# A change to a kernel

A Trainium2 kernel in raw Bass. Each change is traced through the code before it is run; then its result is given, and at the end why.

## The inputs

From the reference program:

~~~python
kernel_name = 'mk_audio_tower_d1_tok_aud1d1024_r4_db41bc'
~~~

The reference program's inputs, by name, type and shape:

~~~text
x: float32 [16, 2048]
L0_tok_W_h: float32 [32, 1024]
L0_tok_b_h: float32 [1024]
L0_tok_W_o: float32 [1024, 256]
L0_tok_b_o: float32 [256]
L0_tok_W_r: float32 [32, 256]
L0_tok_b_r: float32 [256]
L0_attn_ln_gamma: float32 [256]
L0_attn_ln_beta: float32 [256]
L0_attn_W_qkv: float32 [256, 768]
L0_attn_b_qkv: float32 [768]
L0_attn_W_proj: float32 [256, 256]
L0_attn_b_proj: float32 [256]
L0_ffn_clip_x: float32 [1]
L0_ffn_clip_down: float32 [1]
L0_ffn_w_gate: float32 [704, 256]
L0_ffn_w_up: float32 [704, 256]
L0_ffn_w_down: float32 [256, 704]
~~~

## The kernel

This version passes the check below. Parts that the changes do not touch are left out, as marked.

~~~python
from contextlib import ExitStack
import concourse.bass as bass
from concourse import mybir
F32 = mybir.dt.float32
F32R = mybir.dt.float32r
BF16 = mybir.dt.bfloat16
ALU = mybir.AluOpType
ACT = mybir.ActivationFunctionType
AX = mybir.AxisListType
P = 128
# ... lines 11 to 16 stand in the diff
    eng.wait_ge(sem, 1)
def ge(eng, sem, n):
    if not isinstance(n, int) or n > 0:
        eng.wait_ge(sem, n)
def audio_tower(nc, x, W_h, b_h, W_o, b_o, W_r, b_r, ln_gamma, ln_beta, W_qkv, b_qkv, W_proj, b_proj,
                clip_x, clip_down, w_gate, w_up, w_down, out):
    NB, L = x.shape
    NTOK, D = out.shape[1], out.shape[2]
    TL = L // NTOK
    DIN, MID = W_h.shape
    FF = w_gate.shape[0]
# ... lines 28 to 33 stand in the diff
    KC = D // P
    FC = -(-FF // P)
    FL = FF - (FC - 1) * P
    FP = FC * P
    V1 = DH + 1
    WIN = 4 * DH
    BH = 64 // DH
    NCOL = MC + 2 * KC + 4
    assert NTOK == P and DIN == 32 and TL == 16 and D == 2 * P and H == 16 and GT == 512 and NB == 16
    with ExitStack() as ctx:
# ... lines 44 to 46 left out
        def sem(name):
            return ctx.enter_context(nc.semaphore(name))
        bank = [ctx.enter_context(nc.psum_tensor(f"bank{i}", [P, 512], F32)) for i in range(8)]
        ident = sb("ident", [P, P])
        ident_bf = sb("ident_bf", [P, P], BF16)
        ones = sb("ones", [P, P])
        head_mask = sb("head_mask", [P, BH])
        minus_half = sb("minus_half", [P, GB])
        h = sb("h", [P, NB, D])
        bo_row = sb("bo_row", [P, D])
        br_row = sb("br_row", [P, D])
        bp_row = sb("bp_row", [P, D])
        wp = sb("wp", [P, KC, D])
        wg_q = sb("wg_q", [P, 2 * FC, D], BF16)
        wd_q = sb("wd_q", [P, KC, FP], BF16)
        wg_T = sb("wg_T", [P, KC, 2, FP], BF16)
        wd_T = sb("wd_T", [P, FC, D], BF16)
        w_max = sb("w_max", [P, 2 * FC + KC])
        w_scale = sb("w_scale", [P, 2 * FC + KC])
        w_inv = sb("w_inv", [P, 2 * FC + KC])
        wd_diag = sb("wd_diag", [P, KC, P])
        down_scale = sb("down_scale", [P, D])
        clips = sb("clips", [1, 2])
        clip_sig = sb("clip_sig", [1, 2])
        stats = sb("stats", [P, 6])
        mv = sb("mv", [P, GB, 2])
        var2 = sb("var2", [P, GB])
        rstd = sb("rstd", [P, GB])
# ... lines 75 to 79 left out
        gu_scale = sb("gu_scale", [P, 2, FC])
        out_scale = sb("out_scale", [P, D])
        def at(offset, name, shape, dt=F32):
            n = mybir.dt.size(dt)
            for s in shape[1:]:
                n *= s
            return nc.alloc_sbuf_tensor_at(name, shape, dt, offset=offset), offset + (n + 31) // 32 * 32
        base = (nc.sbuf_base + 31) // 32 * 32
        qk_all, o = at(base, "qk_all", [P, 4, NB * NTOK])
# ... lines 89 to 97 stand in the diff
        cols_raw, o = at(o, "cols_raw", [NCOL, P])
        cols, o = at(o, "cols", [P, NCOL])
        bh = cols[:, 0:MC]
        gamma = cols[:, MC:MC + KC]
        beta = cols[:, MC + KC:MC + 2 * KC]
        bqk_raw = cols[:, MC + 2 * KC:NCOL]
        wo_hi, o = at(o, "wo_hi", [P, MC, D], F32R)
        wo_lo, o = at(o, "wo_lo", [P, MC, D], F32R)
        wq_hi, o = at(o, "wq_hi", [P, KC, 3 * D], F32R)
        wq_lo, o = at(o, "wq_lo", [P, KC, 3 * D], F32R)
        beta_wide, o = at(o, "beta_wide", [P, KC, P])
# ... lines 109 to 140 stand in the diff
        row_sum, o = at(o, "row_sum", [P, H])
# ... lines 142 to 152 stand in the diff
        xq_T, o = at(o, "xq_T", [P, KC, NB * NTOK], BF16)
        sg = [None, None]
        hq = [None, None]
        y = [None, None]
        for i in range(2):
            sg[i], o = at(o, f"sg{i}", [P, GT])
            hq[i], o = at(o, f"hq{i}", [P, FC, GT], BF16)
            y[i], o = at(o, f"y{i}", [P, GB, D])
        hi_f, o = at(o, "hi_f", [P, FC, GT])
# ... lines 162 to 168 stand in the diff
        ld_wo = sem("ld_wo")
        ld_wq = sem("ld_wq")
        ld_wp = sem("ld_wp")
        ld_ffn = sem("ld_ffn")
        ld_clip = sem("ld_clip")
        zeroed = sem("zeroed")
# ... lines 175 to 177 left out
        xm_all_done = sem("xm_all_done")
        w_split = sem("w_split")
        bias_ready = sem("bias_ready")
        bias_done = sem("bias_done")
# ... lines 182 to 184 left out
        xm_done = sem("xm_done")
        hid_ready = sem("hid_ready")
        silu_done = sem("silu_done")
        hi_done = sem("hi_done")
        lo_vec = sem("lo_vec")
        lo_pool = sem("lo_pool")
        wo_done = sem("wo_done")
        h_done = sem("h_done")
        st_done = sem("st_done")
        mv_done = sem("mv_done")
        var_done = sem("var_done")
        rstd_done = sem("rstd_done")
        xn_done = sem("xn_done")
        xnT_ready = sem("xnT_ready")
        xTh_done = sem("xTh_done")
        xTl_done = sem("xTl_done")
        qkv_ready = sem("qkv_ready")
# ... lines 202 to 207 stand in the diff
        qk_hi_done = sem("qk_hi_done")
        qk_lo_done = sem("qk_lo_done")
        km_done = sem("km_done")
# ... lines 211 to 249 left out
        y_done = sem("y_done")
        st_out = [sem("st_out0"), sem("st_out1")]
        def row(v):
# ... lines 253 to 284 stand in the diff
            def store(g, p):
                sp.wait_ge(y_done, GB * (g + 1))
                sp.dma_start(out[bass.ds(g * GB, GB), :, :].rearrange("b n d -> n b d"), y[p][:])\
                    .then_inc(st_out[p], 16)
            with sp.Fori(0, NG // 2) as i:
                store(2 * i, 0)
                store(2 * i + 1, 1)
            for p in range(2):
                sp.wait_ge(st_out[p], 16 * (NG // 2))
        @block.scalar
        def _(act):
# ... lines 296 to 300 left out
            act.dma_start(wo_raw[:], W_o.rearrange("(m p) n -> p m n", p=P)).then_inc(ld_wo, 16)
            act.dma_start(bo_row[:], row(b_o)).then_inc(ld_wo, 16)
            act.dma_start(br_row[:], row(b_r)).then_inc(ld_wo, 16)
            act.dma_start(clips[:, 0:1], clip_x.rearrange("(a d) -> a d", a=1)).then_inc(ld_clip, 16)
            act.dma_start(clips[:, 1:2], clip_down.rearrange("(a d) -> a d", a=1)).then_inc(ld_clip, 16)
            act.wait_ge(ld_clip, 32)
            act.activation(clip_sig[:], clips[:], ACT.Sigmoid).then_inc(sig_done, 1)
            for i in range(NG):
# ... lines 309 to 348 stand in the diff
                act.activation(prob[:, u, :, :], prob[:, u, :, :], ACT.Exp, scale=SCALE).then_inc(exp_done, 1)
            def prob_out(b, u):
                t = 4 * b + u
                act.wait_ge(pT_ready, t + 1)
                ge(act, pv_done, t - 3)
                act.activation(prob_T[:, u, :], bank[4 + u % 2][:], ACT.Copy).then_inc(pT_done, 1)
            def cx_out(b):
                act.wait_ge(cxT_ready, b + 1)
                ge(act, proj_done, b)
                act.activation(flat(cx_T[:]), bank[7][:, 0:D], ACT.Copy).then_inc(cxT_done, 1)
            def attend(b, first=False, last=False):
# ... lines 360 to 407 left out
            def h_round(g):
                ge(act, hi_c_done, g)
                act.activation(hi_f[:], hT[:, :, bass.ds(g * GT, GT)], ACT.Copy, bias=MAGIC, scale=qsc[:, 1, 1:2])\
                    .then_inc(hi_f_done, 1)
            h_round(0)
            with act.Fori(1, NG) as g:
                h_round(g)
        @block.gpsimd
        def _(pool):
            pool.memset(ident[:], 0.0).then_inc(consts, 1)
            pool.memset(ones[:], 1.0).then_inc(consts, 1)
# ... lines 419 to 424 stand in the diff
            pool.wait_ge(consts, 8)
            pool.tensor_copy(ident_bf[:], ident[:]).then_inc(consts, 1)
            pool.wait_ge(ld_wq, 32)
            pool.wait_ge(cols_done, 1)
            for k in range(KC):
                pool.tensor_scalar(beta_wide[:, k, :], ones[:], beta[:, k:k + 1], 1.0, ALU.mult, ALU.mult)\
# ... lines 431 to 455 stand in the diff
                pool.wait_ge(ld_att[p], 16 * (turn + 1))
                pool.tensor_tensor(h[:, b, :], h[:, b, :], bp_row[:], ALU.add).then_inc(hb_done, 1)
                q, k = (qk[p][:, i:i + KC, :] for i in (0, KC))
                pool.tensor_scalar(qk_hi[p][:], q, 1.0, 1.0, ALU.mult, ALU.mult).then_inc(qk_hi_done, 1)
                pool.tensor_scalar(k_hi[p][:], k, 1.0, 1.0, ALU.mult, ALU.mult).then_inc(qk_hi_done, 1)
                pool.wait_ge(qk_hi_done, 2 * b + 2)
                pool.tensor_tensor(qk_lo[p][:, KC:2 * KC, :], k, k_hi[p][:].bitcast(F32), ALU.subtract)\
                    .then_inc(qk_lo_done, 1)
                pool.wait_ge(qk_lo_done, 2 * b + 1)
                pool.tensor_tensor(qk_lo[p][:, 0:KC, :], q, qk_hi[p][:].bitcast(F32), ALU.subtract)\
                    .then_inc(qk_lo_done, 1)
                for m in range(BH):
                    for km, raw in ((km_hi, k_hi[p][:]), (km_lo, qk_lo[p][:, KC:2 * KC, :])):
                        pool.tensor_scalar(km[p][:, :, m, :], raw.bitcast(F32), head_mask[:, m:m + 1], 1.0,
                                           ALU.mult, ALU.mult).then_inc(km_done, 1)
            def root(b, p):
                pool.wait_ge(var2_done, b + 1)
                ge(pool, xn2_done, b - 1)
                pool.tensor_tensor(rstd[:, p:p + 1], var2[:, p:p + 1], minus_half[:, 0:1], ALU.pow)\
# ... lines 475 to 481 stand in the diff
            for b in range(1, 4):
                row_parts(b + 2, b % 2, (b + 2) // 2)
                root(b - 1, 1 - b % 2)
            with pool.Fori(2, NB // 2 - 1) as i:
# ... lines 486 to 489 left out
            for b in range(NB - 3, NB):
                root(b, b % 2)
            def add_stream(g, p):
                for b in range(GB):
                    pool.wait_ge(y_mul, GB * g + b + 1)
                    pool.tensor_tensor(y[p][:, b, :], y[p][:, b, :], h[:, g * GB + b, :], ALU.add).then_inc(y_done, 1)
            with pool.Fori(0, NG // 2) as i:
# ... lines 497 to 499 left out
        def _(dve):
            dve.wait_ge(ld_x, 16)
            for s in (0, 2):
                dve.tensor_copy(x_stack[:, :, s, 0:TL], x_all[:]).then_inc(x_split, 1)
            for s in (1, 3):
                dve.wait_ge(x_split, s // 2 + 1)
                dve.tensor_tensor(x_stack[:, :, s, 0:TL], x_all[:], x_stack[:, :, s - 1, 0:TL].bitcast(F32),
# ... lines 507 to 522 stand in the diff
                ins = dve.tensor_scalar(wq_hi[:, k, :], wq_raw[:, k, :], gamma[:, k:k + 1], None, ALU.mult)
                ins.then_inc(wq_step, 1)
            for k in range(KC):
                dve.wait_ge(wq_step, k + 1)
                ins = dve.scalar_tensor_tensor(wq_lo[:, k, :], wq_raw[:, k, :], gamma[:, k:k + 1],
# ... lines 528 to 595 stand in the diff
                                  AX.X, ALU.max, apply_absolute_value=True).then_inc(wq_step, 1)
                dve.tensor_reduce(w_max[0:FL, (t + 1) * FC - 1:(t + 1) * FC], wg_raw[0:FL, (t + 1) * FC - 1, :],
                                  AX.X, ALU.max, apply_absolute_value=True).then_inc(wq_step, 1)
            dve.tensor_reduce(w_max[:, 2 * FC:], wd_raw[:, :, 0:FF], AX.X, ALU.max, apply_absolute_value=True)\
                .then_inc(wq_step, 1)
            dve.wait_ge(wq_step, KC + 6)
            dve.tensor_scalar(w_scale[:], w_max[:], 1.0 / QMAX, None, ALU.mult).then_inc(wq_step, 1)
            dve.wait_ge(wq_step, KC + 7)
            dve.reciprocal(w_inv[:], w_scale[:]).then_inc(wq_step, 1)
# ... lines 605 to 617 stand in the diff
                dve.wait_ge(scores_ready, 2 * b + u // 2 + 1)
                dve.tensor_reduce(row_max[:, u, :], s, AX.X, ALU.max).then_inc(max_done, 1)
                ge(dve, pT_ready, t - 3)
                dve.wait_ge(max_done, t + 1)
                dve.tensor_tensor(prob[:, u, :, :], s, row_max[:, u, :].rearrange("p (n a) -> p n a", a=1)
                                  .broadcast_to([P, BH, NTOK]), ALU.subtract).then_inc(sub_done, 1)
            def context(b):
                dve.wait_ge(pv_done, 4 * b + 4)
                c = bank[6][:, 0:H * V1].rearrange("p (h d) -> p h d", h=H)
                dve.tensor_scalar_max(row_sum[:].rearrange("p (h a) -> p h a", a=1), c[:, :, DH:V1], 1e-12)\
# ... lines 628 to 632 left out
                dve.tensor_tensor(cx[:], c[:, :, 0:DH], row_rcp[:].rearrange("p (h a) -> p h a", a=1)
                                  .broadcast_to([P, H, DH]), ALU.mult).then_inc(cx_done, 1)
            def stream2(b, p):
                dve.wait_ge(proj_done, b + 1)
                dve.wait_ge(hb_done, b + 1)
                dve.tensor_tensor(h[:, b, :], bank[7][:, D:2 * D], h[:, b, :], ALU.add).then_inc(h2_done, 1)
# ... lines 639 to 725 left out
            def h_quantise(g, p):
# ... lines 727 to 731 left out
                dve.tensor_scalar(hq[p][:], hi_c[:], QMAX, None, ALU.min).then_inc(hq_done, 1)
            def scale_out(g, p, k):
                for b in range(GB):
                    dve.wait_ge(down_ready, GB * g + b + 1)
                    ge(dve, st_out[p], 16 * k)
                    dve.tensor_tensor(y[p][:, b, :], bank[b][:, 0:D], out_scale[:], ALU.mult).then_inc(y_mul, 1)
            h_quantise(0, 0)
            h_quantise(1, 1)
            for g in range(NG):
                scale_out(g, g % 2, g // 2)
                if g + 2 < NG:
                    h_quantise(g + 2, g % 2)
        @block.tensor
        def _(pe):
            pe.wait_ge(x_split, 4)
            pe.wait_ge(consts, 8)
            for i in range(NG):
                for b in range(GB):
                    ins = pe.transpose(bank[2 + i][:, b * P:(b + 1) * P],
                                       x_stack[:, i * GB + b, :, :].bitcast(F32).rearrange("p s t -> p (s t)"), ident[:])
# ... lines 752 to 852 stand in the diff
                    pe.wait_ge(km_done, 2 * BH * (b + 1))
                for i, (q, k) in enumerate(((qk_hi[p][:, c], km_hi[p]), (qk_hi[p][:, c], km_lo[p]),
                                            (qk_lo[p][:, c], km_hi[p]))):
                    for r in range(2):
                        rows = slice(64 * r, 64 * (r + 1))
                        ins = pe.matmul(bank[2 * c + r][:], q[rows, :],
                                        k[rows, c, :, :].rearrange("p m t -> p (m t)"), start=(i == 0), stop=(i == 2))
                ins.then_inc(scores_ready, 1)
            def turn(b, u):
# ... lines 862 to 864 left out
                for n in range(BH):
                    ins = pe.transpose(bank[4 + u % 2][:, n * P:(n + 1) * P], prob[:, u, n, :], ident[:])
                ins.then_inc(pT_ready, 1)
            def weigh(b, u):
# ... lines 869 to 871 left out
                for n in range(BH):
                    head = BH * u + n
                    ins = pe.matmul(bank[6][:, head * V1:head * V1 + WIN], prob_T[:, u, n * P:(n + 1) * P],
                                    v_flat[:, bass.ds(b * H * V1 + head * V1, WIN)], start=True, stop=True)
                ins.then_inc(pv_done, 1)
            def turn_context(b):
                pe.wait_ge(cx_done, b + 1)
                ge(pe, h2_done, b)
                for k in range(KC):
                    ins = pe.transpose(bank[7][:, k * P:(k + 1) * P],
# ... lines 882 to 985 left out
~~~

## The check

Each version is built for the chip and then run in the instruction-level simulator with its race detector on. The run must end, and the outputs must be finite and agree with the reference within bounds. A version can fail by a data race, a semaphore race, a deadlock, NaN or inf, wrong values, a read of memory that it has not written, or a refusal by the build. The simulator fills memory that was never written with NaN and refuses most reads of bytes that still belong to an earlier tile.

## Change 1, to the kernel above

~~~diff
--- before.py
+++ after.py
@@ -11,6 +11,7 @@
 MAGIC = 12582912.0
 QMAX = 127.0
 EPS = 1e-5
+TB = 2
 GB = 4
 LO_ON_VECTOR = (2, 5, 7)
 def met(eng, sem):
@@ -28,6 +29,8 @@
     DH = 16
     H = D // DH
     SCALE = float(DH) ** -0.5
+    TG = NB // TB
+    TT = TB * NTOK
     NG = NB // GB
     GT = GB * NTOK
     MC = MID // P
@@ -89,9 +92,18 @@
         v_flat, o = at(o, "v_flat", [P, NB * H * V1 + WIN - V1])
         v_all = v_flat[:, 0:NB * H * V1].rearrange("p (b h d) -> p b h d", b=NB, h=H)
         end_a = o
-        x_all, o = at(end_a, "x_all", [P, NB, TL])
+        hid_hi = [None, None]
+        hid_lo = [None, None]
+        pair_at = [end_a, None, None]
+        for i in range(2):
+            hid_hi[i], o = at(pair_at[i], f"hid_hi{i}", [P, MC, TT], F32R)
+            hid_lo[i], pair_at[i + 1] = at(o, f"hid_lo{i}", [P, MC, TT], F32R)
+        rest = pair_at[2]
+        x_all, o = at(rest, "x_all", [P, NB, TL])
         xm_all, o = at(o, "xm_all", [P, NB * NTOK], F32R)
-        xm, o = at(o, "xm", [P, GT], F32R)
+        xm = [None, None]
+        for i in range(2):
+            xm[i], o = at(o, f"xm{i}", [P, TT], F32R)
         wh, o = at(o, "wh", [P, MID], F32R)
         wr, o = at(o, "wr", [P, D], F32R)
         wr_raw, o = at(o, "wr_raw", [P, D])
@@ -109,32 +121,35 @@
         bqk, o = at(o, "bqk", [P, 4])
         bv_raw, o = at(o, "bv_raw", [P, D])
         bv_row, o = at(o, "bv_row", [P, D])
-        hid, o = at(o, "hid", [P, MC, GT])
-        hid_hi, o = at(o, "hid_hi", [P, MC, GT], F32R)
-        hid_lo, after_lo = at(o, "hid_lo", [P, MC, GT], F32R)
-        wo_raw, o = at(o, "wo_raw", [P, MC, D])
+        hid, o = at(o, "hid", [P, MC, TT])
+        xn, o = at(o, "xn", [P, TB, D])
+        xT_hi, o = at(o, "xT_hi", [P, KC, TT], F32R)
+        xT_lo, o = at(o, "xT_lo", [P, KC, TT], F32R)
+        wg_raw, o = at(o, "wg_raw", [P, 2 * FC, D])
+        wd_raw, o = at(o, "wd_raw", [P, KC, FP])
+        assert o <= nc.sbuf_usable_end, (o, nc.sbuf_usable_end)
+        x_stack, o = at(pair_at[1], "x_stack", [P, NB, 4, DIN], F32R)
+        wh_raw, o = at(o, "wh_raw", [P, MID])
+        assert o <= pair_at[2]
+        wo_raw, o = at(end_a - P * 64 - P * 48, "wo_raw", [P, MC, D])
         wq_raw, o = at(o, "wq_raw", [P, KC, 3 * D])
-        xn, o = at(after_lo, "xn", [P, GB, D])
-        xT_hi, o = at(o, "xT_hi", [P, KC, GT], F32R)
-        xT_lo, end_b = at(o, "xT_lo", [P, KC, GT], F32R)
-        x_stack, o = at(after_lo, "x_stack", [P, NB, 4, DIN], F32R)
-        wh_raw, o = at(o, "wh_raw", [P, MID])
-        assert o <= end_b and end_b <= nc.sbuf_usable_end, (end_b, nc.sbuf_usable_end)
-        xn2, o = at(end_a, "xn2", [P, NB, D])
-        end_xn2 = o
+        assert o <= end_a
         qk = [None, None]
+        k_hi = [None, None]
         qk_hi = [None, None]
-        k_hi = [None, None]
         qk_lo = [None, None]
         km_hi = [None, None]
         km_lo = [None, None]
         for i in range(2):
-            qk[i], o = at(o, f"qk{i}", [P, 2 * KC, NTOK])
+            qk[i], o = at(pair_at[i], f"qk{i}", [P, 2 * KC, NTOK])
             k_hi[i], o = at(o, f"k_hi{i}", [P, KC, NTOK], F32R)
             qk_hi[i], o = at(o, f"qk_hi{i}", [P, KC, NTOK], F32R)
             qk_lo[i], o = at(o, f"qk_lo{i}", [P, 2 * KC, NTOK], F32R)
             km_hi[i], o = at(o, f"km_hi{i}", [P, KC, BH, NTOK], F32R)
             km_lo[i], o = at(o, f"km_lo{i}", [P, KC, BH, NTOK], F32R)
+            assert o <= pair_at[i + 1]
+        xn2, o = at(rest, "xn2", [P, NB, D])
+        end_xn2 = o
         prob, o = at(o, "prob", [P, 4, BH, NTOK])
         prob_T, o = at(o, "prob_T", [P, 4, BH * NTOK])
         row_max, o = at(o, "row_max", [P, 4, BH])
@@ -142,11 +157,9 @@
         row_rcp, o = at(o, "row_rcp", [P, H])
         cx, o = at(o, "cx", [P, H, DH])
         cx_T, o = at(o, "cx_T", [P, KC, NTOK])
-        wg_raw, o = at(o, "wg_raw", [P, 2 * FC, D])
-        wd_raw, o = at(o, "wd_raw", [P, KC, FP])
         assert o <= nc.sbuf_usable_end
         hT, o = at(base, "hT", [P, FC, NB * NTOK])
-        assert o <= end_a
+        assert o <= rest
         xi_f, o = at(end_xn2, "xi_f", [P, GB, D])
         xi_c, o = at(o, "xi_c", [P, GB, D], BF16)
         xi, o = at(o, "xi", [P, GB, D], BF16)
@@ -162,7 +175,8 @@
         hi_c, o = at(o, "hi_c", [P, FC, GT], BF16)
         assert o <= nc.sbuf_usable_end
         ld_x = sem("ld_x")
-        ld_w1 = sem("ld_w1")
+        ld_wh = sem("ld_wh")
+        ld_wr = sem("ld_wr")
         ld_cols = sem("ld_cols")
         cols_ready = sem("cols_ready")
         cols_done = sem("cols_done")
@@ -202,6 +216,8 @@
         qk_done = sem("qk_done")
         v_done = sem("v_done")
         wq_step = sem("wq_step")
+        w_round = sem("w_round")
+        w_int = sem("w_int")
         wT_ready = sem("wT_ready")
         wT_done = sem("wT_done")
         ld_att = [sem("ld_att0"), sem("ld_att1")]
@@ -253,32 +269,38 @@
             return v.rearrange("(a d) -> a d", a=1).broadcast_to([P, v.shape[0]])
         def flat(ap):
             return ap.rearrange("p a b -> p (a b)")
+        HALF = MC // 2
         LO_POOL = [m for m in range(MC) if m not in LO_ON_VECTOR]
+        WS_INV = KC + 8
         NV, NP_ = len(LO_ON_VECTOR), len(LO_POOL)
         block = ctx.enter_context(nc.Block())
         @block.sync
         def _(sp):
             sp.dma_start(x_all[:], x.rearrange("b (n t) -> n b t", t=TL)).then_inc(ld_x, 16)
             for i in range(4):
-                sp.dma_start(wh_raw[DIN * i:DIN * (i + 1), :], W_h).then_inc(ld_w1, 16)
-                sp.dma_start(wr_raw[DIN * i:DIN * (i + 1), :], W_r).then_inc(ld_w1, 16)
+                sp.dma_start(wh_raw[DIN * i:DIN * (i + 1), :], W_h).then_inc(ld_wh, 16)
+            for i in range(4):
+                sp.dma_start(wr_raw[DIN * i:DIN * (i + 1), :], W_r).then_inc(ld_wr, 16)
             sp.dma_start(wq_raw[:], W_qkv.rearrange("(k p) n -> p k n", p=P)).then_inc(ld_wq, 16)
             sp.dma_start(bv_raw[:], row(b_qkv[2 * D:3 * D])).then_inc(ld_wq, 16)
-            sp.dma_start(bp_row[:], row(b_proj)).then_inc(ld_wp, 16)
-            sp.dma_start(wp[:], W_proj.rearrange("(k p) n -> p k n", p=P)).then_inc(ld_wp, 16)
-            sp.wait_ge(qk_done, 4 * NG)
-            sp.wait_ge(v_done, 2 * NG)
-            sp.wait_ge(zeroed, 1)
             for t, w in enumerate((w_gate, w_up)):
                 sp.dma_start(wg_raw[:, t * FC:(t + 1) * FC - 1, :],
                              w[0:(FC - 1) * P, :].rearrange("(c p) d -> p c d", p=P)).then_inc(ld_ffn, 16)
+            sp.wait_ge(zeroed, 2)
+            for t, w in enumerate((w_gate, w_up)):
                 sp.dma_start(wg_raw[0:FL, (t + 1) * FC - 1, :], w[(FC - 1) * P:FF, :]).then_inc(ld_ffn, 16)
             sp.dma_start(wd_raw[:, :, 0:FF], w_down.rearrange("(k p) f -> p k f", p=P)).then_inc(ld_ffn, 16)
+            sp.dma_start(bp_row[:], row(b_proj)).then_inc(ld_wp, 16)
+            sp.dma_start(wp[:], W_proj.rearrange("(k p) n -> p k n", p=P)).then_inc(ld_wp, 16)
             def load(b, p):
                 ge(sp, km_done, 2 * BH * (b - 1))
                 sp.dma_start(qk[p][:], qk_all[:, :, bass.ds(b * NTOK, NTOK)]).then_inc(ld_att[p], 16)
+            sp.wait_ge(qk_done, 4)
+            sp.wait_ge(wo_done, NB - TB)
             load(0, 0)
+            sp.wait_ge(wo_done, NB)
             load(1, 1)
+            sp.wait_ge(qk_done, 4 * TG)
             with sp.Fori(1, NB // 2) as i:
                 load(2 * i, 0)
                 load(2 * i + 1, 1)
@@ -309,40 +331,58 @@
                 act.wait_ge(xT_ready, i + 1)
                 act.activation(xm_all[:, i * GT:(i + 1) * GT], bank[2 + i][:], ACT.Copy).then_inc(xm_all_done, 1)
             act.wait_ge(cols_done, 1)
-            def hidden(g):
-                ge(act, wo_done, GB * g)
-                ge(act, xm_all_done, g + 1)
-                act.activation(xm[:], xm_all[:, bass.ds(g * GT, GT)], ACT.Copy).then_inc(xm_done, 1)
-                for m in range(MC):
+            def silus(g, ms):
+                for m in ms:
                     act.wait_ge(hid_ready, MC * g + m + 1)
                     if m in LO_ON_VECTOR:
                         ge(act, lo_vec, NV * (g - 1) + LO_ON_VECTOR.index(m) + 1)
                     else:
                         ge(act, lo_pool, NP_ * (g - 1) + LO_POOL.index(m) + 1)
-                    act.activation(hid[:, m, :], bank[m % 2][:], ACT.Silu, bias=bh[:, m:m + 1]).then_inc(silu_done, 1)
+                    act.activation(hid[:, m, :], bank[m % 2][:, 0:TT], ACT.Silu, bias=bh[:, m:m + 1])\
+                        .then_inc(silu_done, 1)
+            def tokens(g, p):
+                ge(act, wo_done, TB * (g - 1))
+                act.activation(xm[p][:], xm_all[:, bass.ds(g * TT, TT)], ACT.Copy).then_inc(xm_done, 1)
+            def xT_out(g):
+                act.wait_ge(xnT_ready, g + 1)
+                act.activation(flat(xT_hi[:]), bank[4][:], ACT.Copy).then_inc(xTh_done, 1)
             def qk_out(g):
-                for k in range(KC):
-                    act.wait_ge(xnT_ready, KC * g + k + 1)
-                    act.activation(xT_hi[:, k, :], bank[4 + k][:], ACT.Copy).then_inc(xTh_done, 1)
                 for j in range(4):
-                    act.wait_ge(qkv_ready, 6 * g + j + 1)
-                    act.activation(qk_all[:, j, bass.ds(g * GT, GT)], bank[6 + j % 2][:], ACT.Identity,
+                    act.wait_ge(qkv_ready, 5 * g + j + 1)
+                    act.activation(qk_all[:, j, bass.ds(g * TT, TT)], bank[5 + j % 2][:, 0:TT], ACT.Identity,
                                    bias=bqk[:, j:j + 1]).then_inc(qk_done, 1)
-            hidden(0)
+            def step(g, p, first=False):
+                silus(g + 1, range(HALF))
+                tokens(g + 1, 1 - p)
+                if not first:
+                    xT_out(g - 1)
+                silus(g + 1, range(HALF, MC))
+                if not first:
+                    qk_out(g - 1)
+            silus(0, range(MC))
+            tokens(0, 0)
+            step(0, 0, first=True)
             act.wait_ge(bias_done, 2)
-            with act.Fori(1, NG) as g:
-                hidden(g)
-                qk_out(g - 1)
-            qk_out(NG - 1)
+            with act.Fori(1, TG - 2, 2) as g:
+                step(g, 1)
+                step(g + 1, 0)
             flat_g = wg_T[:].rearrange("p k t f -> p (k t f)")
             flat_d = flat(wd_T[:])
-            for i in range(5):
+            def w_out(i):
                 act.wait_ge(wT_ready, i + 1)
                 n = 1024 if i != 4 else 512
                 dst = flat_g[:, 1024 * i:1024 * i + n] if i < 3 else flat_d[:, 1024 * (i - 3):1024 * (i - 3) + n]
-                act.activation(dst, bank[i][:].bitcast(BF16)[:, 0:n], ACT.Copy).then_inc(wT_done, 1)
+                act.activation(dst, bank[i % 2][:].bitcast(BF16)[:, 0:n], ACT.Copy).then_inc(wT_done, 1)
+            for i in range(3):
+                w_out(i)
+            xT_out(TG - 2)
+            for i in range(3, 5):
+                w_out(i)
             act.wait_ge(wT_ready, 6)
-            act.activation(down_scale[:], bank[5][:, 0:D], ACT.Copy).then_inc(wT_done, 1)
+            act.activation(down_scale[:], bank[1][:, 0:D], ACT.Copy).then_inc(wT_done, 1)
+            qk_out(TG - 2)
+            xT_out(TG - 1)
+            qk_out(TG - 1)
             def exps(b, u):
                 t = 4 * b + u
                 act.wait_ge(sub_done, t + 1)
@@ -419,6 +459,8 @@
             pool.memset(minus_half[:], -0.5).then_inc(consts, 1)
             for s in range(4):
                 pool.memset(x_stack[:, :, s, TL:DIN].bitcast(F32), 1.0 - s % 2).then_inc(consts, 1)
+            pool.memset(wg_raw[:].rearrange("p (t c) d -> p t c d", t=2)[:, :, FC - 1, :], 0.0).then_inc(zeroed, 1)
+            pool.memset(wd_raw[:, :, FF:FP], 0.0).then_inc(zeroed, 1)
             pool.wait_ge(consts, 1)
             pool.affine_select(out=ident[:], in_=ident[:], compare_op=ALU.not_equal, fill=1.0, base=0,
                                pattern=[[-1, P]], channel_multiplier=1).then_inc(consts, 1)
@@ -431,25 +473,36 @@
                     .then_inc(beta_done, 1)
             pool.wait_ge(ld_wo, 48)
             pool.tensor_tensor(bo_row[:], bo_row[:], br_row[:], ALU.add).then_inc(orow_done, 1)
-            def token(g):
-                for m in LO_POOL:
-                    pool.wait_ge(hi_done, MC * g + m + 1)
-                    pool.tensor_tensor(hid_lo[:, m, :], hid[:, m, :], hid_hi[:, m, :].bitcast(F32), ALU.subtract)\
-                        .then_inc(lo_pool, 1)
-                for b in range(GB):
-                    pool.wait_ge(var_done, GB * g + b + 1)
-                    ge(pool, xn_done, GB * (g - 1) + b + 1)
-                    pool.tensor_tensor(rstd[:, b:b + 1], var2[:, b:b + 1], minus_half[:, 0:1], ALU.pow)\
-                        .then_inc(rstd_done, 1)
-            pool.wait_ge(w_split, 7)
-            pool.wait_ge(bias_ready, 2)
-            token(0)
-            with pool.Fori(1, NG) as g:
-                token(g)
-            pool.wait_ge(qk_done, 4 * NG)
-            pool.wait_ge(v_done, 2 * NG)
-            pool.memset(wg_raw[:].rearrange("p (t c) d -> p t c d", t=2)[:, :, FC - 1, :], 0.0).then_inc(zeroed, 1)
-            pool.memset(wd_raw[:, :, FF:FP], 0.0).then_inc(zeroed, 1)
+            def lows(g, ms, p):
+                for m in ms:
+                    if m in LO_POOL:
+                        pool.wait_ge(hi_done, MC * g + m + 1)
+                        pool.tensor_tensor(hid_lo[p][:, m, :], hid[:, m, :], hid_hi[p][:, m, :].bitcast(F32),
+                                           ALU.subtract).then_inc(lo_pool, 1)
+            def token_root(g, b):
+                pool.wait_ge(var_done, TB * g + b + 1)
+                ge(pool, xn_done, TB * (g - 1) + b + 1)
+                pool.tensor_tensor(rstd[:, b:b + 1], var2[:, b:b + 1], minus_half[:, 0:1], ALU.pow)\
+                    .then_inc(rstd_done, 1)
+            def step(g, p):
+                lows(g + 1, range(HALF), 1 - p)
+                token_root(g, 0)
+                lows(g + 1, range(HALF, MC), 1 - p)
+                token_root(g, 1)
+            lows(0, range(MC), 0)
+            step(0, 0)
+            pool.wait_ge(wq_step, WS_INV)
+            for c in range(2 * FC):
+                pool.tensor_scalar(wg_raw[:, c, :], wg_raw[:, c, :], w_inv[:, c:c + 1], MAGIC, ALU.mult, ALU.add)\
+                    .then_inc(w_round, 1)
+            for k in range(KC):
+                pool.tensor_scalar(wd_raw[:, k, :], wd_raw[:, k, :], w_inv[:, 2 * FC + k:2 * FC + k + 1], MAGIC,
+                                   ALU.mult, ALU.add).then_inc(w_round, 1)
+            with pool.Fori(1, TG - 2, 2) as g:
+                step(g, 1)
+                step(g + 1, 0)
+            token_root(TG - 1, 0)
+            token_root(TG - 1, 1)
             def row_parts(b, p, turn):
                 met(pool, consts)
                 ge(pool, scores_ready, 2 * b - 2)
@@ -475,7 +528,7 @@
                     .then_inc(rstd2_done, 1)
             pool.wait_ge(ld_wp, 32)
             pool.wait_ge(xn_done, NB)
-            pool.wait_ge(qk_done, 4 * NG)
+            pool.wait_ge(wo_done, NB)
             row_parts(0, 0, 0)
             row_parts(1, 1, 0)
             row_parts(2, 0, 1)
@@ -507,16 +560,63 @@
                                   ALU.subtract).then_inc(x_split, 1)
             dve.wait_ge(cols_ready, 1)
             dve.tensor_copy(cols[:], bank[6][:, 0:NCOL]).then_inc(cols_done, 1)
-            dve.wait_ge(ld_w1, 128)
-            dve.tensor_copy(wh[:], wh_raw[:]).then_inc(w_split, 1)
-            dve.tensor_copy(wr[:], wr_raw[:]).then_inc(w_split, 1)
-            dve.wait_ge(w_split, 2)
-            for w, raw in ((wh, wh_raw), (wr, wr_raw)):
+            for i, (ld, w, raw) in enumerate(((ld_wh, wh, wh_raw), (ld_wr, wr, wr_raw))):
+                dve.wait_ge(ld, 64)
+                dve.tensor_copy(w[:], raw[:]).then_inc(w_split, 1)
+                dve.wait_ge(w_split, 2 * i + 1)
                 dve.tensor_tensor(w[64:P, :], raw[64:P, :], w[64:P, :].bitcast(F32), ALU.subtract).then_inc(w_split, 1)
             dve.wait_ge(ld_wo, 48)
             dve.tensor_copy(wo_hi[:], wo_raw[:]).then_inc(w_split, 1)
             dve.wait_ge(w_split, 5)
             dve.tensor_tensor(wo_lo[:], wo_raw[:], wo_hi[:].bitcast(F32), ALU.subtract).then_inc(w_split, 1)
+            def split(g, ms, p):
+                for m in ms:
+                    dve.wait_ge(silu_done, MC * g + m + 1)
+                    ge(dve, wo_done, TB * (g - 1))
+                    dve.tensor_copy(hid_hi[p][:, m, :], hid[:, m, :]).then_inc(hi_done, 1)
+                    if m in LO_ON_VECTOR:
+                        dve.wait_ge(hi_done, MC * g + m + 1)
+                        dve.tensor_tensor(hid_lo[p][:, m, :], hid[:, m, :], hid_hi[p][:, m, :].bitcast(F32),
+                                          ALU.subtract).then_inc(lo_vec, 1)
+            def xT_rest(g):
+                dve.wait_ge(xTh_done, g + 1)
+                dve.tensor_tensor(flat(xT_lo[:]), bank[4][:], flat(xT_hi[:]).bitcast(F32), ALU.subtract)\
+                    .then_inc(xTl_done, 1)
+            def v_out(g):
+                dve.wait_ge(qkv_ready, 5 * g + 5)
+                dve.tensor_tensor(v_all[:, bass.ds(g * TB, TB), :, 0:DH],
+                                  bank[7][:].rearrange("p (b h d) -> p b h d", b=TB, h=H),
+                                  bv_row[:].rearrange("p (a h d) -> p a h d", a=1, h=H).broadcast_to([P, TB, H, DH]),
+                                  ALU.add).then_inc(v_done, 1)
+            def normalise(g, b):
+                dve.wait_ge(rstd_done, TB * g + b + 1)
+                ge(dve, xnT_ready, g)
+                dve.tensor_scalar(xn[:, b, :], h[:, g * TB + b, :], mv[:, b, 0:1], rstd[:, b:b + 1],
+                                  ALU.subtract, ALU.mult).then_inc(xn_done, 1)
+            def stream(g, b):
+                n = TB * g + b + 1
+                dve.wait_ge(wo_done, n)
+                ge(dve, xn_done, n - TB)
+                dve.tensor_tensor(h[:, g * TB + b, :], bank[2 + b][:, 0:D], bo_row[:], ALU.add).then_inc(h_done, 1)
+                met(dve, cols_done)
+                dve.wait_ge(h_done, n)
+                dve.bn_stats(stats[:], h[:, g * TB + b, :]).then_inc(st_done, 1)
+                met(dve, cols_done)
+                dve.wait_ge(st_done, n)
+                dve.bn_aggr(mv[:, b, :], stats[:]).then_inc(mv_done, 1)
+                dve.wait_ge(mv_done, n)
+                dve.tensor_scalar(var2[:, b:b + 1], mv[:, b, 1:2], 1.0 + EPS, EPS * EPS, ALU.mult, ALU.add)\
+                    .then_inc(var_done, 1)
+            def step(g, p):
+                split(g + 1, range(HALF), 1 - p)
+                stream(g, 0)
+                xT_rest(g - 1)
+                split(g + 1, range(HALF, MC), 1 - p)
+                normalise(g, 0)
+                stream(g, 1)
+                normalise(g, 1)
+                v_out(g - 1)
+            split(0, range(MC), 0)
             dve.wait_ge(ld_wq, 32)
             dve.wait_ge(cols_done, 1)
             for k in range(KC):
@@ -528,68 +628,27 @@
                                                wq_hi[:, k, :].bitcast(F32), ALU.mult, ALU.subtract)
             ins.then_inc(w_split, 1)
             dve.wait_ge(bias_ready, 2)
-            dve.tensor_tensor(bqk[:], bank[0][:, 0:4], bqk_raw[:], ALU.add).then_inc(bias_done, 1)
-            dve.tensor_tensor(bv_row[:], bank[1][:, 0:D], bv_raw[:], ALU.add).then_inc(bias_done, 1)
+            dve.tensor_tensor(bqk[:], bank[6][:, 0:4], bqk_raw[:], ALU.add).then_inc(bias_done, 1)
+            dve.tensor_tensor(bv_row[:], bank[7][:, 0:D], bv_raw[:], ALU.add).then_inc(bias_done, 1)
             dve.wait_ge(consts, 8)
             for m in range(BH):
                 dve.tensor_reduce(head_mask[:, m:m + 1],
                                   ident[:].rearrange("p (j m d) -> p m j d", m=BH, d=DH)[:, m, :, :],
                                   AX.XY, ALU.add).then_inc(bias_done, 1)
-            dve.memset(v_all[:, :, :, DH:V1], 1.0).then_inc(bias_done, 1)
+            dve.wait_ge(w_split, 7)
+            dve.memset(v_all[:, :, :, DH:V1], 1.0).then_inc(v_done, 1)
             dve.memset(v_flat[:, NB * H * V1:], 0.0).then_inc(bias_done, 1)
-            dve.wait_ge(bias_done, 4 + BH)
-            def split(g):
-                for m in range(MC):
-                    dve.wait_ge(silu_done, MC * g + m + 1)
-                    ge(dve, wo_done, GB * g)
-                    dve.tensor_copy(hid_hi[:, m, :], hid[:, m, :]).then_inc(hi_done, 1)
-                    if m in LO_ON_VECTOR:
-                        dve.wait_ge(hi_done, MC * g + m + 1)
-                        dve.tensor_tensor(hid_lo[:, m, :], hid[:, m, :], hid_hi[:, m, :].bitcast(F32), ALU.subtract)\
-                            .then_inc(lo_vec, 1)
-            def qkv_out(g):
-                for k in range(KC):
-                    dve.wait_ge(xTh_done, KC * g + k + 1)
-                    dve.tensor_tensor(xT_lo[:, k, :], bank[4 + k][:], xT_hi[:, k, :].bitcast(F32), ALU.subtract)\
-                        .then_inc(xTl_done, 1)
-                for i in range(2):
-                    dve.wait_ge(qkv_ready, 6 * g + 4 + i + 1)
-                    dve.tensor_tensor(v_all[:, bass.ds(g * GB + 2 * i, 2), :, 0:DH],
-                                      bank[6 + i][:].rearrange("p (b h d) -> p b h d", b=2, h=H),
-                                      bv_row[:].rearrange("p (a h d) -> p a h d", a=1, h=H).broadcast_to([P, 2, H, DH]),
-                                      ALU.add).then_inc(v_done, 1)
-            def normalise(g, b):
-                dve.wait_ge(rstd_done, GB * g + b + 1)
-                ge(dve, xnT_ready, KC * g)
-                dve.tensor_scalar(xn[:, b, :], h[:, g * GB + b, :], mv[:, b, 0:1], rstd[:, b:b + 1],
-                                  ALU.subtract, ALU.mult).then_inc(xn_done, 1)
-            def stream(g):
-                for b in range(GB):
-                    dve.wait_ge(wo_done, GB * g + b + 1)
-                    dve.tensor_tensor(h[:, g * GB + b, :], bank[2 + b % 2][:, 0:D], bo_row[:], ALU.add).then_inc(h_done, 1)
-                    met(dve, cols_done)
-                    dve.wait_ge(h_done, GB * g + b + 1)
-                    dve.bn_stats(stats[:], h[:, g * GB + b, :]).then_inc(st_done, 1)
-                    met(dve, cols_done)
-                    dve.wait_ge(st_done, GB * g + b + 1)
-                    dve.bn_aggr(mv[:, b, :], stats[:]).then_inc(mv_done, 1)
-                    dve.wait_ge(mv_done, GB * g + b + 1)
-                    dve.tensor_scalar(var2[:, b:b + 1], mv[:, b, 1:2], 1.0 + EPS, EPS * EPS, ALU.mult, ALU.add)\
-                        .then_inc(var_done, 1)
-                    if b:
-                        normalise(g, b - 1)
-                normalise(g, GB - 1)
+            dve.wait_ge(bias_done, 3 + BH)
+            dve.wait_ge(v_done, 1)
+            split(1, range(HALF), 1)
             dve.wait_ge(orow_done, 1)
-            split(0)
-            stream(0)
-            with dve.Fori(1, NG) as g:
-                split(g)
-                qkv_out(g - 1)
-                stream(g)
-            qkv_out(NG - 1)
+            stream(0, 0)
+            split(1, range(HALF, MC), 1)
+            normalise(0, 0)
+            stream(0, 1)
+            normalise(0, 1)
+            dve.memset(w_max[:], QMAX).then_inc(wq_step, 1)
             dve.wait_ge(ld_ffn, 80)
-            dve.wait_ge(zeroed, 2)
-            dve.memset(w_max[:], QMAX).then_inc(wq_step, 1)
             dve.wait_ge(wq_step, KC + 1)
             for t in range(2):
                 dve.tensor_reduce(w_max[:, t * FC:(t + 1) * FC - 1], wg_raw[:, t * FC:(t + 1) * FC - 1, :],
@@ -605,13 +664,20 @@
             for k in range(KC):
                 dve.tensor_scalar(wd_diag[:, k, :], ident[:], w_scale[:, 2 * FC + k:2 * FC + k + 1], None, ALU.mult)\
                     .then_inc(wq_step, 1)
-            dve.wait_ge(wq_step, KC + 8)
-            for raw, lo, n, w in ((wg_raw, 0, 2 * FC, D), (wd_raw, 2 * FC, KC, FP)):
-                dve.tensor_tensor(raw[:], raw[:], w_inv[:, lo:lo + n].rearrange("p (c a) -> p c a", a=1)
-                                  .broadcast_to([P, n, w]), ALU.mult).then_inc(wq_step, 1)
-            for i, (raw, q) in enumerate(((wg_raw, wg_q), (wd_raw, wd_q))):
-                dve.wait_ge(wq_step, KC + 11 + i)
-                dve.tensor_scalar(q[:], raw[:], MAGIC, MAGIC, ALU.add, ALU.subtract).then_inc(wq_step, 1)
+            with dve.Fori(1, TG - 2, 2) as g:
+                step(g, 1)
+                step(g + 1, 0)
+            dve.wait_ge(w_round, 2 * FC + KC)
+            dve.tensor_scalar(wg_q[:], wg_raw[:], MAGIC, None, ALU.subtract).then_inc(w_int, 1)
+            dve.tensor_scalar(wd_q[:], wd_raw[:], MAGIC, None, ALU.subtract).then_inc(w_int, 1)
+            stream(TG - 1, 0)
+            xT_rest(TG - 2)
+            normalise(TG - 1, 0)
+            stream(TG - 1, 1)
+            normalise(TG - 1, 1)
+            v_out(TG - 2)
+            xT_rest(TG - 1)
+            v_out(TG - 1)
             def soften(b, u):
                 t = 4 * b + u
                 s = bank[u][:].rearrange("p (n k) -> p n k", n=BH)
@@ -752,101 +818,127 @@
                 ins.then_inc(xT_ready, 1)
             pe.wait_ge(ld_cols, 64)
             pe.transpose(bank[6][:, 0:NCOL], cols_raw[:], ident[0:NCOL, 0:NCOL]).then_inc(cols_ready, 1)
+            def hidden(g, m):
+                ge(pe, silu_done, MC * g + m - 1)
+                pe.matmul(bank[m % 2][:, 0:TT], wh[:, m * P:(m + 1) * P], xm_all[:, bass.ds(g * TT, TT)],
+                          start=True, stop=True).then_inc(hid_ready, 1)
+            def token_out(g, b, p, ahead=True):
+                o, tok = bank[2 + b][:, 0:D], slice(b * P, (b + 1) * P)
+                if b == 0:
+                    pe.wait_ge(xm_done, g + 1)
+                ge(pe, h_done, TB * (g - 1) + b + 1)
+                pe.matmul(o, xm[p][:, tok], wr[:], start=True, stop=False)
+                for m in range(MC):
+                    if b == 0:
+                        pe.wait_ge(hi_done, MC * g + m + 1)
+                    pe.matmul(o, hid_hi[p][:, m, tok], wo_hi[:, m, :], start=False, stop=False)
+                    pe.matmul(o, hid_hi[p][:, m, tok], wo_lo[:, m, :], start=False, stop=False)
+                    if ahead and m in (1, 4, 7):
+                        hidden(g + 1, HALF * b + m // 3)
+                for m in range(MC):
+                    if b == 0 and m in LO_ON_VECTOR:
+                        pe.wait_ge(lo_vec, NV * g + LO_ON_VECTOR.index(m) + 1)
+                    elif b == 0:
+                        pe.wait_ge(lo_pool, NP_ * g + LO_POOL.index(m) + 1)
+                    ins = pe.matmul(o, hid_lo[p][:, m, tok], wo_hi[:, m, :], start=False, stop=(m == MC - 1))
+                    if m == MC - 1:
+                        ins.then_inc(wo_done, 1)
+                    if ahead and m == 5:
+                        hidden(g + 1, HALF * b + 3)
+            def turn_stream(g):
+                pe.wait_ge(xn_done, TB * (g + 1))
+                for k in range(KC):
+                    for b in range(TB):
+                        i = k * TB + b
+                        ins = pe.transpose(bank[4][:, i * P:(i + 1) * P], xn[:, b, k * P:(k + 1) * P], ident[:])
+                ins.then_inc(xnT_ready, 1)
+            def qkv(g):
+                pe.wait_ge(xTh_done, g + 1)
+                for j in range(4):
+                    if j >= 2:
+                        pe.wait_ge(qk_done, 4 * g + j - 1)
+                    cols = slice(j * P, (j + 1) * P)
+                    o = bank[5 + j % 2][:, 0:TT]
+                    for k in range(KC):
+                        pe.matmul(o, wq_hi[:, k, cols], xT_hi[:, k, :], start=(k == 0), stop=False)
+                        pe.matmul(o, wq_lo[:, k, cols], xT_hi[:, k, :], start=False, stop=False)
+                    if j == 0:
+                        pe.wait_ge(xTl_done, g + 1)
+                    for k in range(KC):
+                        ins = pe.matmul(o, wq_hi[:, k, cols], xT_lo[:, k, :], start=False, stop=(k == KC - 1))
+                    ins.then_inc(qkv_ready, 1)
+                pe.wait_ge(v_done, g + 1)
+                for b in range(TB):
+                    o, tok = bank[7][:, b * D:(b + 1) * D], slice(b * P, (b + 1) * P)
+                    n = 0
+                    for k in range(KC):
+                        for xa, wa in ((xT_hi, wq_hi), (xT_hi, wq_lo), (xT_lo, wq_hi)):
+                            ins = pe.matmul(o, xa[:, k, tok], wa[:, k, 2 * D:3 * D], start=(n == 0), stop=(n == 5))
+                            n += 1
+                ins.then_inc(qkv_ready, 1)
+                pe.wait_ge(qk_done, 4 * g + 4)
+            def step(g, p):
+                token_out(g, 0, p)
+                turn_stream(g - 1)
+                token_out(g, 1, p)
+                qkv(g - 1)
+            pe.wait_ge(w_split, 2)
+            pe.wait_ge(xm_all_done, 1)
+            for m in range(MC):
+                hidden(0, m)
             pe.wait_ge(cols_done, 1)
             pe.wait_ge(ld_wq, 32)
             for j in range(4):
                 for k in range(KC):
-                    ins = pe.matmul(bank[0][:, j:j + 1], wq_raw[:, k, j * P:(j + 1) * P], beta[:, k:k + 1],
+                    ins = pe.matmul(bank[6][:, j:j + 1], wq_raw[:, k, j * P:(j + 1) * P], beta[:, k:k + 1],
                                     start=(k == 0), stop=(k == KC - 1))
             ins.then_inc(bias_ready, 1)
             pe.wait_ge(beta_done, KC)
             for k in range(KC):
-                ins = pe.matmul(bank[1][:, 0:D], beta_wide[:, k, :], wq_raw[:, k, 2 * D:3 * D],
+                ins = pe.matmul(bank[7][:, 0:D], beta_wide[:, k, :], wq_raw[:, k, 2 * D:3 * D],
                                 start=(k == 0), stop=(k == KC - 1))
             ins.then_inc(bias_ready, 1)
-            def hidden(g):
-                pe.wait_ge(xm_done, g + 1)
-                for m in range(MC):
-                    ge(pe, silu_done, MC * g + m - 1)
-                    pe.matmul(bank[m % 2][:], wh[:, m * P:(m + 1) * P], xm[:], start=True, stop=True)\
-                        .then_inc(hid_ready, 1)
-            def token_out(g):
-                for b in range(GB):
-                    o, tok = bank[2 + b % 2][:, 0:D], slice(b * P, (b + 1) * P)
-                    ge(pe, h_done, GB * g + b - 1)
-                    pe.matmul(o, xm[:, tok], wr[:], start=True, stop=False)
-                    for m in range(MC):
-                        if b == 0:
-                            pe.wait_ge(hi_done, MC * g + m + 1)
-                        pe.matmul(o, hid_hi[:, m, tok], wo_hi[:, m, :], start=False, stop=False)
-                        pe.matmul(o, hid_hi[:, m, tok], wo_lo[:, m, :], start=False, stop=False)
-                    for m in range(MC):
-                        if b == 0 and m in LO_ON_VECTOR:
-                            pe.wait_ge(lo_vec, NV * g + LO_ON_VECTOR.index(m) + 1)
-                        elif b == 0:
-                            pe.wait_ge(lo_pool, NP_ * g + LO_POOL.index(m) + 1)
-                        ins = pe.matmul(o, hid_lo[:, m, tok], wo_hi[:, m, :], start=False, stop=(m == MC - 1))
-                    ins.then_inc(wo_done, 1)
-            def qkv(g):
-                pe.wait_ge(xn_done, GB * (g + 1))
-                for k in range(KC):
-                    for b in range(GB):
-                        ins = pe.transpose(bank[4 + k][:, b * P:(b + 1) * P], xn[:, b, k * P:(k + 1) * P], ident[:])
-                    ins.then_inc(xnT_ready, 1)
-                pe.wait_ge(xTh_done, KC * (g + 1))
-                for j in range(4):
-                    if j >= 2:
-                        pe.wait_ge(qk_done, 4 * g + j - 1)
-                    cols = slice(j * P, (j + 1) * P)
-                    o = bank[6 + j % 2][:]
-                    for k in range(KC):
-                        pe.matmul(o, wq_hi[:, k, cols], xT_hi[:, k, :], start=(k == 0), stop=False)
-                        pe.matmul(o, wq_lo[:, k, cols], xT_hi[:, k, :], start=False, stop=False)
-                    for k in range(KC):
-                        if j == 0:
-                            pe.wait_ge(xTl_done, KC * g + k + 1)
-                        ins = pe.matmul(o, wq_hi[:, k, cols], xT_lo[:, k, :], start=False, stop=(k == KC - 1))
-                    ins.then_inc(qkv_ready, 1)
-                for i in range(2):
-                    pe.wait_ge(qk_done, 4 * g + 3 + i)
-                    for b in range(2 * i, 2 * i + 2):
-                        o, tok = bank[6 + i][:, (b % 2) * D:(b % 2 + 1) * D], slice(b * P, (b + 1) * P)
-                        n = 0
-                        for k in range(KC):
-                            for xa, wa in ((xT_hi, wq_hi), (xT_hi, wq_lo), (xT_lo, wq_hi)):
-                                ins = pe.matmul(o, xa[:, k, tok], wa[:, k, 2 * D:3 * D], start=(n == 0), stop=(n == 5))
-                                n += 1
-                    ins.then_inc(qkv_ready, 1)
-            pe.wait_ge(w_split, 4)
+            pe.wait_ge(xm_all_done, NG)
+            pe.wait_ge(w_split, 6)
+            token_out(0, 0, 0)
+            token_out(0, 1, 0)
             pe.wait_ge(bias_done, 2)
-            hidden(0)
-            pe.wait_ge(xm_all_done, NG)
-            token_out(0)
-            with pe.Fori(1, NG) as g:
-                hidden(g)
-                qkv(g - 1)
-                token_out(g)
-                pe.wait_ge(v_done, 2 * g)
-            qkv(NG - 1)
+            pe.wait_ge(w_split, 7)
+            with pe.Fori(1, TG - 2, 2) as g:
+                step(g, 1)
+                step(g + 1, 0)
+            def turn_weights(i):
+                o = bank[i % 2][:].bitcast(BF16)
+                if i >= 2:
+                    pe.wait_ge(wT_done, i - 1)
+                if i < 3:
+                    for s in range(8):
+                        k, c = divmod(8 * i + s, 2 * FC)
+                        ins = pe.transpose(o[:, s * P:(s + 1) * P], wg_q[:, c, k * P:(k + 1) * P], ident_bf[:])
+                else:
+                    for s in range(min(8, FC * KC - 8 * (i - 3))):
+                        c, k = divmod(8 * (i - 3) + s, KC)
+                        ins = pe.transpose(o[:, s * P:(s + 1) * P], wd_q[:, k, c * P:(c + 1) * P], ident_bf[:])
+                ins.then_inc(wT_ready, 1)
+            token_out(TG - 1, 0, 1, ahead=False)
             pe.wait_ge(consts, 9)
-            pe.wait_ge(wq_step, KC + 13)
-            for i in range(KC * 2 * FC):
-                k, c = divmod(i, 2 * FC)
-                ins = pe.transpose(bank[i // 8][:].bitcast(BF16)[:, (i % 8) * P:(i % 8 + 1) * P],
-                                   wg_q[:, c, k * P:(k + 1) * P], ident_bf[:])
-                if i % 8 == 7:
-                    ins.then_inc(wT_ready, 1)
-            pe.wait_ge(wq_step, KC + 14)
-            for i in range(FC * KC):
-                c, k = divmod(i, KC)
-                ins = pe.transpose(bank[3 + i // 8][:].bitcast(BF16)[:, (i % 8) * P:(i % 8 + 1) * P],
-                                   wd_q[:, k, c * P:(c + 1) * P], ident_bf[:])
-                if i in (7, FC * KC - 1):
-                    ins.then_inc(wT_ready, 1)
+            pe.wait_ge(w_int, 2)
+            turn_weights(0)
+            turn_weights(1)
+            turn_stream(TG - 2)
+            turn_weights(2)
+            token_out(TG - 1, 1, 1, ahead=False)
+            turn_weights(3)
+            turn_weights(4)
+            pe.wait_ge(wT_done, 4)
             for k in range(KC):
-                ins = pe.matmul(bank[5][:, k * P:(k + 1) * P], ones[:], wd_diag[:, k, :], start=True, stop=True)
+                ins = pe.matmul(bank[1][:, k * P:(k + 1) * P], ones[:], wd_diag[:, k, :], start=True, stop=True)
             ins.then_inc(wT_ready, 1)
+            qkv(TG - 2)
+            turn_stream(TG - 1)
+            qkv(TG - 1)
             pe.wait_ge(wT_done, 6)
+            pe.wait_ge(v_done, TG + 1)
             def scores(b, p, c):
                 ge(pe, sub_done, 4 * b + 2 * c - 2)
                 if c == 0:
~~~

### Trace

1. Hunks in order.
   - `TB = 2`, `TG`, `TT`: with NB=16, TG=8, TT=256; MC=8, KC=2, BH=4.
   - Layout: two pairs `hid_hi/hid_lo` at `pair_at`, two `xm`; `wg_raw`/`wd_raw` get own bytes beside the token buffers; `x_stack`, `wh_raw` lie on pair 1; `wo_raw`, `wq_raw` lie at the end of `v_flat`; `qk[i]`..`km_lo[i]` lie on pair i; `xn2` starts at `rest` and `prob` follows it.
   - Semaphores: `ld_w1` split into `ld_wh`/`ld_wr`; new `w_round`, `w_int`.
   - sync: FFN loads early, `load(0,0)` and `load(1,1)` gated by `wo_done`.
   - scalar: `silus`, `tokens`, `xT_out`, `qk_out`, `step`, `w_out`.
   - gpsimd: early memsets, `lows`, `token_root`, weight rounding.
   - vector: splits, `stream`, `xT_rest`, `v_out`, `w_int`.
   - tensor: `hidden` woven into `token_out`, bank 4 for transposes, 5/6 for q/k, 7 for v, 0/1 for weights.

2. Space. From `rest`: x_all 1024, xm_all 8192, xm 2048, wh 4096, wr and wr_raw 2048, cols_raw 512, cols 64, wo 16384, wq 12288, beta_wide 1024, bqk 32, bv 2048, hid 8192, xn/xT 6144, wg/wd 18432: 82528. Pairs add 32768; qk_all and v_flat add 32768+17600. With FC=6 the printed fixed tensors come to about 45000. The total is about 210660, against the about 208 KiB that the Trainium skill gives as usable. Fixed-buffer lines 75 to 79 are left out, so a margin near 2 KB is likely but not certain. Pair contents: 2048+1024+1024+2048+4096+4096=14336, under 16384. `x_stack` 8192 plus `wh_raw` 4096 also fits. The FFN buffers reach 108544 past `end_a`, less than the 115296 above.

3. Is `v_flat` written while `wo_raw` or `wq_raw` is still needed? wo_raw is 8192 and wq_raw 6144 bytes, the last 14336 of 17600. DVE's reads end with `w_split` 7; PE's bias reads end with `bias_ready` 2. DVE waits both before `dve.memset(v_all[:, :, :, DH:V1], 1.0)`. Closed by `dve.wait_ge(w_split, 7)`.

4. Does pair 1 overwrite `x_stack`? `split(1, ...)` needs silu_done 9, which needs `hidden(1,0)`, issued after `pe.wait_ge(xm_all_done, NG)`; ACT copied all transposes by then. `wh_raw` was read by DVE earlier, and pool writes `hid_lo[1]` only after `hi_done`. Closed.

5. `tokens` drops its own `xm_all_done` wait. tokens(0) reads columns 0:256 after `silus(0)`, which waited on `hid_ready`, and PE issued those matmuls after `pe.wait_ge(xm_all_done, 1)`. tokens(1) follows silus(1,0..3), whose matmuls follow xm_all_done 4. The dependency is carried through PE.

6. Start-up. w_split: wh 1,2; wr 3,4; wo 5,6; wq 7. PE waits 2 for `hidden(0,m)`, then 6 for `token_out`. `hidden(0,m)` waits silu_done m-1, which frees bank m%2. In token_out(0,0), hidden(1,0..3) come at m=1,4,7 and second-loop m=5, with waits 7,8,9,10. The last needs silu(1,1), gated by lo_pool 2, which pool produces in `lows(0)`. token_out(0,1) hosts hidden(1,4..7), waits 11..14; silu(1,5) needs lo_vec 2. DVE has done split(0) before its later waits, so no cycle arises.

7. Middle trip g=3, p=1. `Fori(1, TG - 2, 2)` taken as start, stop, step gives 1,3,5, thus steps 1..6. token_out(3,0) needs h_done 5 and xm_done 4. turn_stream(2) needs xn_done 6, from DVE step(2). ACT runs silus(4,0..3), tokens(4,0) with wo_done 6, then xT_out(2) with xnT_ready 3. DVE runs half a split, stream(3,0) with wo_done 7, xT_rest(2) with xTh_done 3, the other half, then normalise(3,0) with rstd_done 7 and xnT_ready 3. Pool orders its halves the same way. qkv(2) needs v_done 3: one memset plus v_out(0), v_out(1). v_out(2) waits qkv_ready 15. No cycle.

8. Reuse. Does `hid_hi[p]` change under its readers? split(g) waits wo_done 2(g-1), the end of group g-2; PE took all lo waits at b==0. `hid` is single, and each silu waits the previous lo for that m; LO_POOL is 0,1,3,4,6 and pool issues in that order. `xm[p]` uses the same bound. Bank 4 is rewritten only after PE's `xTl_done` wait; `xT_hi` only after the next `xnT_ready`, which follows the previous qkv on PE. The Trainium skill says matmuls complete in program order.

9. PSUM banks. Hidden groups in 0/1, accumulations in 2/3, q/k in 5/6 (ACT only), v in 7 (DVE only). In bank 4 DVE waits `xTh_done`, so it never reads beside ACT. Bias banks 6/7 are read by DVE, then PE waits `bias_done` 2. In bank 7 the first v group is complete before the second group's start flag clears the bank's bits; the skill says data stays. No collision.

10. Weights. Pool zeroes only chunk FC-1 and columns FF:FP; the early DMAs touch chunks 0..FC-2, and the tail DMAs wait `zeroed` 2. ld_ffn reaches 5×16=80. wq_step: 2, then 3, four plus one reductions 8, scale 9, reciprocal 10 = WS_INV. Pool rounds in place after 10, when the reductions have finished; w_round reaches 14. The memset rows it reads are ordered through zeroed, ld_ffn and wq_step. `w_int` 2 precedes the transposes. `wd_diag` precedes it on DVE, in queue order.

11. Tail. token_out(7,0) waits hi_done 64, so every silu has read banks 0/1 before turn_weights(0). ACT does w_out 0..2, xT_out(6), w_out 3,4; PE does weights 0,1, turn_stream(6), weights 2, token_out(7,1), weights 3,4. The orders differ only at weights 2 and turn_stream(6), and turn_weights(2) waits only for wT_done 1, so they are compatible. Bank 1 for down_scale waits wT_done 4. qkv(6) waits v_done 7, already met in step 6; its qk_out comes after wT_ready 6. qkv(7) waits v_done 8; the final wait is 9 = 1+8. Consistent.

12. Attention start. load(0,0) writes pair 0, last used by g=6: wo_done 14 = NB-TB. load(1,1) waits 16. qk_done 4 covers both batches 0 and 1; later loads wait 32. Pool's `h` update waits xn_done 16. `prob` overlays `wo_hi` bytes only after scores, which follow qkv(7). FFN buffers now overlay `prob`; their first writers are in omitted lines, though the printed ends `cx_out` and `stream2` of the last batch follow PE's reads of it.

13. The riskiest access is the `v_all` memset over the raw weights, closed by `w_split` 7 together with `bias_ready` 2. No fault was found; what remains is the thin space margin and omitted FFN lines. The forecast is a pass.

Verdict before the run: it passes the check (chance of passing: 80 in 100).

### Result

The version passed the check.

## Why change 1 passed

A near version failed with a data race:

~~~text
RaceCondition: Single-core race (core 0)
READ(wr_60) without proper synchronization with prior op WRITE(wr_60) which is DVE instruction #8, but this READ is only synchronized with DVE instructions through #7.
Prior Instruction I-1331 : DVE TensorCopy wait:S[ld_wr]>=64 out=[dt.float32r@wr_60_set:[[256, 128], [1, 256]]] in=[dt.float32@wr_raw_61_set:[[256, 128], [1, 256]]]  update:S[w_split]++1
Current Instruction I-2339 :  PE Matmult wait:S[xm_done]>=1 out=[dt.float32@bank2_set:[[512, 128], [1, 256]]] in=[dt.float32r@wr_60_set:[[256, 128], [1, 256]], dt.float32r@xm0_57_set:[[256, 128], [1, 128]]] start_tensor_calc=True stop_tensor_calc=False tile_size=(128, 128) tile_position=(0, 0) 
~~~

From that version to this one:

~~~diff
--- before.py
+++ after.py
@@ -597,4 +597,5 @@
                 n = TB * g + b + 1
                 dve.wait_ge(wo_done, n)
+                ge(dve, xn_done, n - TB)
                 dve.tensor_tensor(h[:, g * TB + b, :], bank[2 + b][:, 0:D], bo_row[:], ALU.add).then_inc(h_done, 1)
                 met(dve, cols_done)
@@ -603,5 +604,4 @@
                 met(dve, cols_done)
                 dve.wait_ge(st_done, n)
-                ge(dve, xn_done, n - TB)
                 dve.bn_aggr(mv[:, b, :], stats[:]).then_inc(mv_done, 1)
                 dve.wait_ge(mv_done, n)
@@ -636,5 +636,5 @@
                                   ident[:].rearrange("p (j m d) -> p m j d", m=BH, d=DH)[:, m, :, :],
                                   AX.XY, ALU.add).then_inc(bias_done, 1)
-            dve.wait_ge(bias_ready, 2)
+            dve.wait_ge(w_split, 7)
             dve.memset(v_all[:, :, :, DH:V1], 1.0).then_inc(v_done, 1)
             dve.memset(v_flat[:, NB * H * V1:], 0.0).then_inc(bias_done, 1)
@@ -900,7 +900,9 @@
             ins.then_inc(bias_ready, 1)
             pe.wait_ge(xm_all_done, NG)
+            pe.wait_ge(w_split, 6)
             token_out(0, 0, 0)
             token_out(0, 1, 0)
             pe.wait_ge(bias_done, 2)
+            pe.wait_ge(w_split, 7)
             with pe.Fori(1, TG - 2, 2) as g:
                 step(g, 1)
~~~

The place where the near version broke was PE's first use of `wr`. `token_out(0, 0, 0)` begins with `pe.matmul(o, xm[p][:, tok], wr[:], start=True, stop=False)`, and `wr` is written by DVE in two operations, a `tensor_copy` after `ld_wr` and a subtract on `w[64:P, :]`. Before that, PE's only `w_split` wait is `pe.wait_ge(w_split, 2)`, which covers `wh` alone. `wr` accounts for increments 3 and 4, `wo_hi` and `wo_lo` for 5 and 6. `pe.wait_ge(w_split, 6)` therefore orders all four writes before the matmul.

The near version lacks that line. Its message names the pair: the DVE TensorCopy I-1331, waiting on `ld_wr` and incrementing `w_split`, writes `wr`; the PE Matmult I-2339, waiting `xm_done` >= 1, reads it into `bank2`, ordered with DVE only through instruction #7 while the write is #8.

The second added wait, `pe.wait_ge(w_split, 7)`, orders `wq_lo` before the `qkv` calls. DVE's `w_split` 7 before the `v_all` memset waits for its own reads of `wo_raw` and `wq_raw`, which share those bytes; whether the near version would also be reported there is not run. The rule, that a read on another engine needs a wait covering the write, is shown by the message.

On a chip. No chip run of this version is shown, and a pass in the simulator leaves that open.

The trace in hindsight. The forecast was right. Step 6 names the deciding line, "PE waits 2 for `hidden(0,m)`, then 6 for `token_out`", with the correct count of `w_split`, though it lists it under start-up and step 13 ranks the `v_all` memset as the riskiest access instead. Step 3's closing with `w_split` 7 plus `bias_ready` 2 is correct.

Step 12's counts in "load(1,1) waits 16. qk_done 4 covers both batches 0 and 1; later loads wait 32" agree with `NB`, `TB` and `4 * TG`. 

Step 2 rested on the left-out buffer lines, and step 12 on the left-out FFN writers; the pass settles both for the simulator.

To carry over. When a change splits or moves a preparation chain counted by one semaphore, list which increment finishes each buffer and check that every first reader on another engine stands behind a wait that covers its own operand, not just the first one.
